# Indirect scatter and gather on the GpSimd queue, a register-indexed weight load on the sync queue, and the semaphores that tie them into the start-up phase

A Trainium2 kernel in raw Bass, reviewed for correctness before it was run.

## The reference

~~~python
import numpy as np
import jax
import jax.numpy as jnp
def _softmax(x, axis=-1):
    return jax.nn.softmax(x, axis=axis)
def _gelu(x):
    return jax.nn.gelu(x, approximate=True)
def _silu(x):
    return jax.nn.silu(x)
def _sigmoid(x):
    return jax.nn.sigmoid(x)
def _layernorm(x, axis=-1, eps=1e-05):
    m = jnp.mean(x, axis=axis, keepdims=True)
    v = jnp.var(x, axis=axis, keepdims=True)
    return (x - m) / jnp.sqrt(v + eps)
def _scatter_add(tgt, idx, src, axis=0):
    return tgt.at[idx].add(src)
def _segment_sum(src, seg, n):
    return jax.ops.segment_sum(src, seg, n)
kernel_name = 'mk_xattn_ffn_d2_seqx_r4_0a30f8'
def setup_inputs(seed: int=0):
    np.random.seed(seed)
    _w = jnp.asarray
    def _rec_inputs():
        import jax
        import jax.numpy as jnp
        _rk = jax.random.key(seed)
        x = -0.0002928 + 1 * jax.random.normal(jax.random.fold_in(_rk, 1), (16, 112, 256), jnp.float32)
        _lenS = 112 - jax.random.randint(jax.random.fold_in(_rk, 7), (16,), 0, max(1, 112 // 4) + 1, jnp.int32)
        _lenS2 = 375 - jax.random.randint(jax.random.fold_in(_rk, 8), (16,), 0, max(1, 375 // 4) + 1, jnp.int32)
        _ctx_1024P = jax.random.normal(jax.random.fold_in(_rk, 11), (16, 16, 256), jnp.float32)
        _ctx_1024c = jax.random.dirichlet(jax.random.fold_in(_rk, 511), 0.3 * jnp.ones((16,), jnp.float32), (16, 375))
        _ctx_1024t = jnp.einsum('bsk,bkd->bsd', _ctx_1024c, _ctx_1024P)
        _ctx_1024t = _ctx_1024t * jax.lax.rsqrt(jnp.mean(jnp.square(_ctx_1024t)) + 1e-12) * 0.953939
        ctx_1024 = -1.39393e-06 + 0.999914 * (_ctx_1024t + 0.3 * jax.random.normal(jax.random.fold_in(_rk, 611), (16, 375, 256), jnp.float32))
        _validS = jnp.arange(112)[None, :] < _lenS[:, None]
        _validS2 = jnp.arange(375)[None, :] < _lenS2[:, None]
        _causal = jnp.tril(jnp.ones((112, 112), dtype=bool))
        mask_BxS_bk1 = jnp.broadcast_to(_validS[:, :], (16, 112))
        return (x, ctx_1024, mask_BxS_bk1)
    x, ctx_1024, mask_BxS_bk1 = _rec_inputs()
    def _L0_xattn_setup():
        import jax, jax.numpy as jnp
        import numpy as np
        HEADS = 16
        DIM_HEAD = 64
        SCALE = DIM_HEAD ** (-0.5)
        key = jax.random.key(seed)
        ks = jax.random.split(key, 7)
        b, n, m, d = (2, 512, 512, 256)
        inner = HEADS * DIM_HEAD
        patch_embed = jax.random.normal(ks[0], (b, n, d), dtype=jnp.float32)
        pixel_embed = jax.random.normal(ks[1], (b, m, d), dtype=jnp.float32)
        s = 1.0 / np.sqrt(d)
        Wq = jax.random.normal(ks[2], (d, inner), dtype=jnp.float32) * s
        Wk = jax.random.normal(ks[3], (d, inner), dtype=jnp.float32) * s
        Wv = jax.random.normal(ks[4], (d, inner), dtype=jnp.float32) * s
        Wo = jax.random.normal(ks[5], (inner, d), dtype=jnp.float32) * (1.0 / np.sqrt(inner))
        bo = jax.random.normal(ks[6], (d,), dtype=jnp.float32) * 0.01
        return {'patch_embed': patch_embed, 'pixel_embed': pixel_embed, 'Wq': Wq, 'Wk': Wk, 'Wv': Wv, 'Wo': Wo, 'bo': bo}
    _L0_xattn_all = _L0_xattn_setup()
    _L0_xattn_in = {k: v for k, v in _L0_xattn_all.items() if k in ('Wq', 'Wk', 'Wv', 'Wo', 'bo')}
    del _L0_xattn_all
    def _L0_ffn_setup():
        import jax, jax.numpy as jnp
        import numpy as np
        D_MODEL = 256
        HIDDEN = 1024
        N_ROUTING = 2
        key = jax.random.key(seed)
        ks = jax.random.split(key, 10)
        s = 0.02
        x = jax.random.normal(ks[0], (4, 1024, D_MODEL), dtype=jnp.float32)
        gate_w = jax.random.normal(ks[1], (N_ROUTING, D_MODEL), dtype=jnp.float32) * s
        w1 = jax.random.normal(ks[2], (N_ROUTING, D_MODEL, HIDDEN), dtype=jnp.float32) * s
        b1 = jax.random.normal(ks[3], (N_ROUTING, HIDDEN), dtype=jnp.float32) * s
        w2 = jax.random.normal(ks[4], (N_ROUTING, HIDDEN, D_MODEL), dtype=jnp.float32) * s
        b2 = jax.random.normal(ks[5], (N_ROUTING, D_MODEL), dtype=jnp.float32) * s
        sw1 = jax.random.normal(ks[6], (D_MODEL, HIDDEN), dtype=jnp.float32) * s
        sb1 = jax.random.normal(ks[7], (HIDDEN,), dtype=jnp.float32) * s
        sw2 = jax.random.normal(ks[8], (HIDDEN, D_MODEL), dtype=jnp.float32) * s
        sb2 = jax.random.normal(ks[9], (D_MODEL,), dtype=jnp.float32) * s
        return {'x': x, 'gate_w': gate_w, 'w1': w1, 'b1': b1, 'w2': w2, 'b2': b2, 'sw1': sw1, 'sb1': sb1, 'sw2': sw2, 'sb2': sb2}
    _L0_ffn_all = _L0_ffn_setup()
    _L0_ffn_in = {k: v for k, v in _L0_ffn_all.items() if k in ('gate_w', 'w1', 'b1', 'w2', 'b2', 'sw1', 'sb1', 'sw2', 'sb2')}
    del _L0_ffn_all
    def _L1_xattn_setup():
        import jax, jax.numpy as jnp
        import numpy as np
        B, S, D = (16, 512, 256)
        NEG_BIG = 1000000000.0
        key0 = jax.random.key(seed)
        kq, kk, kv, km = jax.random.split(key0, 4)
        query = jax.random.normal(kq, (B, S, D), dtype=jnp.float32)
        key = jax.random.normal(kk, (B, S, D), dtype=jnp.float32)
        value = jax.random.normal(kv, (B, S, D), dtype=jnp.float32)
        mask = jax.random.randint(km, (B, S), 0, 2).astype(jnp.bool_)
        return {'query': query, 'key': key, 'value': value, 'mask': mask}
    _L1_xattn_all = _L1_xattn_setup()
    _L1_xattn_in = {k: v for k, v in _L1_xattn_all.items() if k in ()}
    del _L1_xattn_all
    def _L1_ffn_setup():
        import jax, jax.numpy as jnp
        import numpy as np
        EPS = 1e-05
        key = jax.random.key(seed)
        kx, kw, kb = jax.random.split(key, 3)
        B, S, K, N = (8, 2048, 256, 256)
        x = jax.random.normal(kx, (B, S, K), dtype=jnp.float32)
        W = jax.random.normal(kw, (N, K), dtype=jnp.float32) * 0.02
        weight_scale = jnp.maximum(jnp.max(jnp.abs(W), axis=1, keepdims=True) / 127.0, EPS)
        weight_int8 = jnp.clip(jnp.round(W / weight_scale), -128, 127).astype(jnp.int8)
        bias = jax.random.normal(kb, (N,), dtype=jnp.float32) * 0.01
        return {'x': x, 'weight_int8': weight_int8, 'weight_scale': weight_scale, 'bias': bias}
    _L1_ffn_all = _L1_ffn_setup()
    _L1_ffn_in = {k: v for k, v in _L1_ffn_all.items() if k in ('weight_int8', 'weight_scale', 'bias')}
    del _L1_ffn_all
    return {'x': x, 'ctx_1024': ctx_1024, 'mask_BxS_bk1': mask_BxS_bk1, 'L0_xattn_Wq': _L0_xattn_in['Wq'], 'L0_xattn_Wk': _L0_xattn_in['Wk'], 'L0_xattn_Wv': _L0_xattn_in['Wv'], 'L0_xattn_Wo': _L0_xattn_in['Wo'], 'L0_xattn_bo': _L0_xattn_in['bo'], 'L0_ffn_gate_w': _L0_ffn_in['gate_w'], 'L0_ffn_w1': _L0_ffn_in['w1'], 'L0_ffn_b1': _L0_ffn_in['b1'], 'L0_ffn_w2': _L0_ffn_in['w2'], 'L0_ffn_b2': _L0_ffn_in['b2'], 'L0_ffn_sw1': _L0_ffn_in['sw1'], 'L0_ffn_sb1': _L0_ffn_in['sb1'], 'L0_ffn_sw2': _L0_ffn_in['sw2'], 'L0_ffn_sb2': _L0_ffn_in['sb2'], 'L1_ffn_weight_int8': _L1_ffn_in['weight_int8'], 'L1_ffn_weight_scale': _L1_ffn_in['weight_scale'], 'L1_ffn_bias': _L1_ffn_in['bias']}
def reference(x, ctx_1024, mask_BxS_bk1, L0_xattn_Wq, L0_xattn_Wk, L0_xattn_Wv, L0_xattn_Wo, L0_xattn_bo, L0_ffn_gate_w, L0_ffn_w1, L0_ffn_b1, L0_ffn_w2, L0_ffn_b2, L0_ffn_sw1, L0_ffn_sb1, L0_ffn_sw2, L0_ffn_sb2, L1_ffn_weight_int8, L1_ffn_weight_scale, L1_ffn_bias):
    import jax
    import jax.numpy as jnp
    def _L0_xattn_ref(patch_embed, pixel_embed, Wq, Wk, Wv, Wo, bo):
        import jax, jax.numpy as jnp
        import numpy as np
        HEADS = 16
        DIM_HEAD = 64
        SCALE = DIM_HEAD ** (-0.5)
        b, n, _ = patch_embed.shape
        h, dh = (HEADS, DIM_HEAD)
        q = patch_embed @ Wq
        k = pixel_embed @ Wk
        v = pixel_embed @ Wv
        q = q.reshape(b, n, h, dh)
        k = k.reshape(b, -1, h, dh)
        v = v.reshape(b, -1, h, dh)
        sim = jnp.einsum('bihd,bjhd->bhij', q, k) * SCALE
        attn = jax.nn.softmax(sim, axis=-1)
        out = jnp.einsum('bhij,bjhd->bihd', attn, v)
        out = out.reshape(b, n, h * dh)
        return out @ Wo + bo
    def _L0_ffn_ref(x, gate_w, w1, b1, w2, b2, sw1, sb1, sw2, sb2):
        import jax, jax.numpy as jnp
        import numpy as np
        D_MODEL = 256
        HIDDEN = 1024
        N_ROUTING = 2
        B, S, D = x.shape
        xf = x.reshape(-1, D)
        gate_scores = xf @ gate_w.T
        gate_probs = jax.nn.softmax(gate_scores, axis=-1)
        top1 = jnp.argmax(gate_probs, axis=-1)
        one_hot = jax.nn.one_hot(top1, N_ROUTING, dtype=xf.dtype)
        masked = xf[None, :, :] * one_hot.T[:, :, None]
        h = jax.nn.relu(jnp.einsum('end,edh->enh', masked, w1) + b1[:, None, :])
        expert_out = jnp.einsum('enh,ehd->end', h, w2) + b2[:, None, :]
        routing_output = expert_out.sum(axis=0)
        shared = jax.nn.relu(xf @ sw1 + sb1) @ sw2 + sb2
        return (routing_output + shared).reshape(B, S, D)
    def _L1_xattn_ref(query, key, value, mask):
        import jax, jax.numpy as jnp
        import numpy as np
        B, S, D = (16, 512, 256)
        NEG_BIG = 1000000000.0
        d = query.shape[-1]
        scale = 1.0 / jnp.sqrt(jnp.asarray(d, dtype=query.dtype))
        e = jnp.einsum('bid,bjd->bij', query, key) * scale
        m = mask.astype(query.dtype)[:, :, None]
        e = e - (1.0 - m) * NEG_BIG
        a = jax.nn.softmax(e, axis=-1)
        return jnp.einsum('bij,bjd->bid', a, value)
    def _L1_ffn_ref(x, weight_int8, weight_scale, bias):
        import jax, jax.numpy as jnp
        import numpy as np
        EPS = 1e-05
        B, S, K = x.shape
        x2 = x.reshape(-1, K)
        x_scale = jnp.maximum(jnp.abs(x2).max() / 127.0, EPS)
        x_int8 = jnp.clip(jnp.round(x2 / x_scale), -128, 127).astype(jnp.int8)
        acc_i32 = jax.lax.dot_general(x_int8, weight_int8.T, dimension_numbers=(((1,), (0,)), ((), ())), preferred_element_type=jnp.int32)
        out = acc_i32.astype(jnp.float32) * x_scale * weight_scale.T
        out = out + bias
        return out.reshape(B, S, -1)
    x = x + _L0_xattn_ref(_layernorm(x, axis=-1), ctx_1024, L0_xattn_Wq, L0_xattn_Wk, L0_xattn_Wv, L0_xattn_Wo, L0_xattn_bo)
    x = x + _L0_ffn_ref(_layernorm(x, axis=-1), L0_ffn_gate_w, L0_ffn_w1, L0_ffn_b1, L0_ffn_w2, L0_ffn_b2, L0_ffn_sw1, L0_ffn_sb1, L0_ffn_sw2, L0_ffn_sb2)
    x = x + _L1_xattn_ref(_layernorm(x, axis=-1), ctx_1024, ctx_1024, mask_BxS_bk1)
    x = x + _L1_ffn_ref(_layernorm(x, axis=-1), L1_ffn_weight_int8, L1_ffn_weight_scale, L1_ffn_bias)
    return x
_drawn_inputs = setup_inputs
def setup_inputs(seed=0):
    import zlib
    import numpy as np
    out = dict(_drawn_inputs(seed))
    spreads = {}
    factors = {'L0_xattn_bo': 5.261,
     'L0_ffn_b1': 6.048,
     'L0_ffn_sb1': 7.82,
     'L0_ffn_sb2': 3.414,
     'L1_ffn_bias': 7.477}
    for name, (base, spread) in spreads.items():
        noise = np.random.default_rng([zlib.crc32(name.encode()), seed]).standard_normal(out[name].shape)
        drawn = base * np.exp(spread * noise) if base else spread * noise
        out[name] = jnp.asarray(drawn.astype(out[name].dtype))
    for name, factor in factors.items():
        out[name] = (out[name] * factor).astype(out[name].dtype)
    return out
~~~

## The kernel before

This version passed the check below.

Parts that the change does not touch are left out, as marked.

~~~python
from contextlib import ExitStack
import concourse.bass as bass
from concourse import mybir
F32 = mybir.dt.float32
F32R = mybir.dt.float32r
BF16 = mybir.dt.bfloat16
I8 = mybir.dt.int8
U8 = mybir.dt.uint8
I32 = mybir.dt.int32
ALU = mybir.AluOpType
ACT = mybir.ActivationFunctionType
AX = mybir.AxisListType
P = 128
LN_EPS = 1e-5
QUANT_EPS = 1e-5
NEG_BIG = 1e9
QMAX = 127.0
ROUND_MAGIC = 1.5 * 2.0 ** 23
RSQRT_MAGIC = float(0x5F3759DF)
NORM_OPS = 13
def split_products(pairs):
    (a_hi, a_lo), (b_hi, b_lo) = pairs
# ... lines 23 to 25 left out
def build_program(nc, x, ctx_t, ctx_n, row_mask, wq, wk, wv, wo, bo, gate, ffn_up, ffn_b1, ffn_down, ffn_b2,
                  w_int8, w_scale, q_bias, out):
    S, B, D = x.shape
    KT = D // P
    C = ctx_n.shape[1]
    CP = C + C % 2
    JT = 3
    CJ = C // JT
    INNER = wq.shape[2]
    DH = 64
    H = INNER // DH
    HH = H // 2
    PAIRS = HH // 2
    HID = ffn_up.shape[3]
    MT = HID // P
    SCALE = DH ** -0.5
    XSCALE = D ** -0.5
    assert JT * CJ == C and CJ <= P and S <= P and INNER == 2 * 512 and H * S <= 4 * 512
    GB = 4
    NG = B // GB
    GT = GB * S
    STAGES = 3 * MT
    SHARED, EXPERT0, EXPERT1 = 0, 1, 2
    SMALL_LOADS = 7
    QUAD = 4
    with ExitStack() as ctx:
        def sb(name, shape, dt=F32, stack=ctx):
            return stack.enter_context(nc.sbuf_tensor(name, shape, dt))
        def sem(name):
            return ctx.enter_context(nc.semaphore(name))
        bank = [ctx.enter_context(nc.psum_tensor(f"bank{i}", [P, 512], F32)) for i in range(8)]
# ... lines 57 to 78 left out
        gate_diff = sb("gate_diff", [P, KT])
        gate_rep = sb("gate_rep", [P, KT, P])
        mask_words = sb("mask_words", [S, B // 4], I32)
        mask_u8 = mask_words[:, :].bitcast(U8)
        mask_bias = sb("mask_bias", [S, B])
        neg_max = sb("neg_max", [S, HH])
# ... lines 85 to 94 left out
        with ExitStack() as shared:
            wo_hi, wo_lo = (sb(f"wo_{n}", [P, H // 2, D], F32R, shared) for n in ("hi", "lo"))
        stage = [sb(f"stage{i}", [P, 2048]) for i in range(2)]
        up_hi, up_lo, down_hi, down_lo = {}, {}, {}, {}
        def ffn_weights(e, stack):
# ... lines 100 to 104 left out
        with ExitStack() as attn:
# ... lines 106 to 109 left out
            ctx_hi, ctx_lo = (sb(f"ctx_{n}", [P, KT, CP], F32R, attn) for n in ("hi", "lo"))
            k_parts, q_parts = [None, None], [None, None]
            k_parts[0] = sb("k_parts0", [P, 2, PAIRS, CP], F32R, attn)
            q_parts[0] = sb("q_parts0", [P, 2, PAIRS, S], F32R, attn)
# ... lines 114 to 122 left out
        ring_more = [sb(f"ring_more{i}", [P, JT * D + KT * CP]) for i in range(2)]
        ring = [stage[0][:, :], stage[1][:, :], ring_more[0][:, :], ring_more[1][:, :]]
        ring_n = [r[0:CJ, 0:JT * D].rearrange("p (j d) -> p j d", j=JT) for r in ring]
        ring_t = [r[:, JT * D:JT * D + KT * CP].rearrange("p (k c) -> p k c", k=KT) for r in ring]
        with ExitStack() as ffn:
# ... lines 128 to 135 left out
            ffn_weights(EXPERT1, ffn)
        spare = [r[:, JT * D + KT * CP:] for r in stage]
        energy = [r[0:S, 0:C] for r in spare]
        attn_p = energy
# ... lines 140 to 152 left out
        ratio_shift = sb("ratio_shift", [S, B])
        mean_rstd = sb("mean_rstd", [S, B])
        result = [r[0:S, 0:GB * D] for r in ring]
        x_loaded = [sem(f"x_loaded{i}") for i in range(2)]
        small_loaded = sem("small_loaded")
        bo_loaded = sem("bo_loaded")
        ws_loaded = sem("ws_loaded")
        wq_loaded = [sem(f"wq_loaded{c}") for c in range(2)]
        wo_loaded = sem("wo_loaded")
        half_loaded = [sem(f"half_loaded{i}") for i in range(4)]
        stage_loaded = [sem(f"stage_loaded{i}") for i in range(2)]
        weights_hi = sem("weights_hi")
        weights_split = sem("weights_split")
        ctx_loaded = sem("ctx_loaded")
        ctx_rounded = sem("ctx_rounded")
        ctx_split = sem("ctx_split")
        consts = sem("consts")
        pool_step = sem("pool_step")
        xn_ready = [sem(f"xn_ready{i}") for i in range(3)]
        xn_turned = [sem(f"xn_turned{i}") for i in range(3)]
        xn_t_ready = [sem(f"xn_t_ready{i}") for i in range(3)]
        bo_added = sem("bo_added")
        proj_ready = [sem(f"proj_ready{i}") for i in range(2)]
        proj_used = [sem(f"proj_used{i}") for i in range(2)]
        hi_ready = sem("hi_ready")
        scores_ready = sem("scores_ready")
        max_ready = sem("max_ready")
        exp_ready = sem("exp_ready")
        rcp_ready = sem("rcp_ready")
        probs_ready = sem("probs_ready")
        turned_ready = sem("turned_ready")
        probs_t_ready = [sem(f"probs_t_ready{i}") for i in range(2)]
        heads_ready = sem("heads_ready")
        heads_t_ready = sem("heads_t_ready")
        heads_split = sem("heads_split")
        wo_rounded = sem("wo_rounded")
        wo_split = sem("wo_split")
        wo_ready = sem("wo_ready")
        x_added = sem("x_added")
        gate_step = sem("gate_step")
        gate_ready = sem("gate_ready")
        not_one_ready = sem("not_one_ready")
        xs_step = sem("xs_step")
        xs_ready = sem("xs_ready")
        up_ready = sem("up_ready")
        relu_ready = sem("relu_ready")
        hid_rounded = sem("hid_rounded")
        hid_ready = sem("hid_ready")
        down_ready = sem("down_ready")
        y_ready = sem("y_ready")
        y_turned = sem("y_turned")
        y_added = sem("y_added")
        ring_n_loaded = [sem(f"ring_n_loaded{i}") for i in range(4)]
        ring_t_loaded = [sem(f"ring_t_loaded{i}") for i in range(4)]
        energy_ready = sem("energy_ready")
        masked_ready = sem("masked_ready")
        neg_ready = sem("neg_ready")
        p2_ready = sem("p2_ready")
        p2_turned = sem("p2_turned")
        p2_t_ready = sem("p2_t_ready")
        rcp2_ready = sem("rcp2_ready")
        mix_ready = sem("mix_ready")
        x2_added = sem("x2_added")
        scale_step = sem("scale_step")
        all_max = sem("all_max")
        extreme_step = sem("extreme_step")
        mask_ready = sem("mask_ready")
        ratio_ready = sem("ratio_ready")
        clip_ready = sem("clip_ready")
        own_ratio_ready = sem("own_ratio_ready")
        clipped = sem("clipped")
        query_ready = sem("query_ready")
        xi_turned = sem("xi_turned")
        xi_t_ready = sem("xi_t_ready")
        acc_ready = sem("acc_ready")
        scaled_ready = sem("scaled_ready")
        bias_added = sem("bias_added")
        result_ready = [sem(f"result_ready{i}") for i in range(NG)]
        vector_result_ready = sem("vector_result_ready")
        out_stored = sem("out_stored")
        block = ctx.enter_context(nc.Block())
        Q_UNIT, K_UNIT, V_UNIT = 0, 1, 5
        WO_STEP = 4
        NORM_STEP = 6
        TURN_Y_STAGE, UPDATE_STAGE, STATS_STAGE, MOMENTS_STAGE, RSTD_STAGE, NORMAL_STAGE = 1, 2, 3, 4, 5, 8
        GATE_STAGE, TURN_GROUP_STAGE = 7, 9
        PROJECT_STAGE, SUM_STAGE, NORM2_STAGE, TOKENS_STAGE = 0, 1, 2, 10
        ATTEND_STAGES = (11, 13, 15, 17)
        def attending(n, step):
            return [j for j, start in enumerate(ATTEND_STAGES) if start + step == n]
        def attention_banks(j, tail):
            return (bank[2 + j % 2], bank[4 + j % 2], bank[6 + j % 2]) if tail else (bank[5], bank[6], bank[7])
        def gate_bank(g):
            return bank[1] if isinstance(g, int) and g == 0 else bank[5]
        def unit_count(f, k):
            return 4 * f + k // 2 + 1
        def hi_count(f, k):
            return 5 * f + k + 1
        def halves(b, last):
            return [(0, 2 * b, True, b), (1, 2 * b + 1, not last, b + 1)]
        SCORE_BANKS, HEADS_BANK, TURN_BANK, SUM_BANK, TOKENS_BANK = bank[2:6], bank[6], bank[7], bank[0], bank[1]
        def turn_bank(i, project):
            return TURN_BANK if project or i % 2 == 0 else bank[0]
        PIECES = []
        for c in range(2):
            for src, hi, lo in ((wk, wk_hi, wk_lo), (wv, wv_hi, wv_lo)):
                half = slice(512 * c, 512 * c + 512)
                PIECES.append((src[:, :, half], hi[:, :, half], lo[:, :, half],
                               stage[len(PIECES) % 2][:, 1024 * c:1024 * c + 1024]
                               .rearrange("p (a b) -> p a b", a=KT)))
        FFN_PIECE = len(PIECES)
        for e in range(3):
            for src, hi, lo in ((ffn_up[e], up_hi[e], up_lo[e]), (ffn_down[e], down_hi[e], down_lo[e])):
                PIECES.append((src, hi[:, :, :], lo[:, :, :], stage[len(PIECES) % 2][:, :]
                               .rearrange("p (a b) -> p a b", a=src.shape[1])))
        EXPERT_PIECE = FFN_PIECE + 2
        SPLIT_STAGES = (4, 6, 10, 12)
        VECTOR_RATIOS = (2, 2, 1, 1)
        VECTOR_SUMS = [(2, 1), (3, 1)]
        @block.sync
        def _(eng):
            def load_piece(i):
                src, _, _, place = PIECES[i]
                if i >= FFN_PIECE:
                    eng.wait_ge(weights_split, i - 1)
                eng.dma_start(place, src).then_inc(half_loaded[i] if i < FFN_PIECE else stage_loaded[i % 2], 16)
            def load_wq(c):
                half = slice(512 * c, 512 * c + 512)
                eng.dma_start(wq_sb[:, :, half], wq[:, :, half]).then_inc(wq_loaded[c], 16)
            eng.dma_start(x_all[:, 0:GB, :], x[:, 0:GB, :]).then_inc(x_loaded[0], 16)
            eng.wait_ge(consts, 1)
            eng.dma_start(ctx_raw[:, :, 0:C], ctx_t[0]).then_inc(ctx_loaded, 16)
            load_piece(0)
            load_wq(0)
            load_piece(1)
            load_piece(2)
            load_wq(1)
            eng.dma_start(bo_row[:, :], bo.rearrange("(a n) -> a n", a=1).broadcast_to([S, D])) \
               .then_inc(bo_loaded, 16)
            load_piece(3)
            eng.dma_start(x_all[:, GB:B, :], x[:, GB:B, :]).then_inc(x_loaded[1], 16)
            eng.wait_ge(ctx_split, 1)
            eng.dma_start(ctx_raw[:, :, 0:C], ctx_t[1]).then_inc(ctx_loaded, 16)
            eng.dma_start(wo_sb[:, :, :], wo).then_inc(wo_loaded, 16)
            def batch(b):
                eng.wait_ge(ctx_split, b + 2)
                eng.dma_start(ctx_raw[:, :, 0:C], ctx_t[b + 2]).then_inc(ctx_loaded, 16)
            load_piece(FFN_PIECE)
            load_piece(FFN_PIECE + 1)
            batch(0)
            eng.dma_start(b1_col[:, :, :], ffn_b1).then_inc(small_loaded, 16)
            eng.dma_start(b2_part[:, :, :], ffn_b2).then_inc(small_loaded, 16)
            eng.dma_start(gate_in[:, :, :], gate).then_inc(small_loaded, 16)
            eng.dma_start(mask_words[:, :], row_mask).then_inc(small_loaded, 16)
            eng.dma_start(wi_words[:, :, :], w_int8).then_inc(small_loaded, 16)
            for j in range(2):
                eng.dma_start(qb_row[:, j, :], q_bias.rearrange("(a n) -> a n", a=1).broadcast_to([S, D])) \
                   .then_inc(small_loaded, 16)
            with eng.Fori(1, B - 2) as b:
                batch(b)
            eng.wait_ge(wo_ready, 2 * B)
            for i in range(EXPERT_PIECE, len(PIECES)):
                load_piece(i)
            for j in range(2):
                eng.dma_start(ws_row[:, j * D:(j + 1) * D],
                              w_scale.rearrange("(a n) -> a n", a=1).broadcast_to([S, D])).then_inc(ws_loaded, 16)
            def load_ring_n(b, r):
                eng.dma_start(ring_n[r], ctx_n[b].rearrange("(j p) d -> p j d", j=JT)).then_inc(ring_n_loaded[r], 16)
            def load_ring_t(b, r):
                eng.dma_start(ring_t[r][:, :, 0:C], ctx_t[b]).then_inc(ring_t_loaded[r], 16)
            eng.wait_ge(weights_split, len(PIECES))
            for r in range(4):
                load_ring_t(r, r)
                load_ring_n(r, r)
            with eng.Fori(1, B // 4) as q:
                for r in range(4):
                    eng.wait_ge(energy_ready, 4 * q + r - 3)
                    load_ring_t(4 * q + r, r)
                    eng.wait_ge(mix_ready, 4 * q + r - 3)
                    load_ring_n(4 * q + r, r)
            for i in range(NG):
                for j in range(2):
                    if (i, j) in VECTOR_SUMS:
                        eng.wait_ge(vector_result_ready, VECTOR_SUMS.index((i, j)) + 1)
                    else:
                        eng.wait_ge(result_ready[i], j + 1)
                    b = GB * i + 2 * j
                    eng.dma_start(out[:, b:b + 2, :], result[i][:, 2 * D * j:2 * D * j + 2 * D]
                                  .rearrange("s (g d) -> s g d", g=2)).then_inc(out_stored, 16)
            eng.wait_ge(out_stored, 16 * 2 * NG)
        @block.gpsimd
        def _(eng):
            eng.memset(ctx_raw[:, :, C:CP], 0.0).then_inc(consts, 1)
            eng.memset(ident[:, :], 0.0).then_inc(pool_step, 1)
            eng.memset(ident_b[:, :], 0.0).then_inc(pool_step, 1)
            eng.wait_ge(pool_step, 2)
            eng.affine_select(out=ident[:, :], in_=ident[:, :], compare_op=ALU.not_equal, fill=1.0, base=0,
                              pattern=[[-1, P]], channel_multiplier=1).then_inc(consts, 1)
            eng.affine_select(out=ident_b[:, :], in_=ident_b[:, :], compare_op=ALU.not_equal, fill=1.0, base=0,
                              pattern=[[-1, P]], channel_multiplier=1).then_inc(consts, 1)
            def add_bo(b):
                eng.wait_ge(xn_ready[0], b + 1)
                eng.tensor_tensor(x_all[:, b, :], x_all[:, b, :], bo_row[:, :], ALU.add).then_inc(bo_added, 1)
            def batch(b, last=False):
                for c, u, project, _ in halves(b, last):
                    for s in range(HH):
                        g = HH * u + s
                        if s == 4 and c == 1 and not last:
                            add_bo(b + 1)
                        eng.wait_ge(rcp_ready, g + 1)
                        eng.tensor_tensor(probs[s][:, :], probs[s][:, :], row_rcp[:, s:s + 1].broadcast_to([S, C]),
                                          ALU.mult).then_inc(probs_ready, 1)
            eng.wait_ge(bo_loaded, 16)
            add_bo(0)
            batch(0)
            with eng.Fori(1, B - 1) as b:
                batch(b)
            batch(B - 1, last=True)
            def add_bias(i):
                for j in range(2):
                    b = GB * i + 2 * j
                    eng.tensor_tensor(x_biased[:, b:b + 2, :], x_all[:, b:b + 2, :], qb_row[:, :, :], ALU.add) \
                       .then_inc(bias_added, 1)
            eng.wait_ge(down_ready, NG)
            for i in range(NG - 1):
                eng.wait_ge(x2_added, GB * (i + 1))
                add_bias(i)
            eng.wait_ge(scale_step, 2)
            eng.partition_all_reduce(abs_all[:, :], abs_row[:, :], S, bass.bass_isa.ReduceOp.max).then_inc(all_max, 1)
            eng.wait_ge(x2_added, B)
            add_bias(NG - 1)
            for i in range(NG):
                for j in range(2):
                    if (i, j) in VECTOR_SUMS:
                        continue
                    eng.wait_ge(scaled_ready, 2 * i + j + 1)
                    eng.wait_ge(bias_added, 2 * i + j + 1)
                    half = result[i][:, 2 * D * j:2 * D * j + 2 * D]
                    eng.tensor_tensor(half, half, x_biased[:, GB * i + 2 * j:GB * i + 2 * j + 2, :]
                                      .rearrange("s a d -> s (a d)"), ALU.add).then_inc(result_ready[i], 1)
        @block.scalar
        def _(eng):
            def piece_hi(i):
                _, hi, _, place = PIECES[i]
                if i < FFN_PIECE:
                    eng.wait_ge(half_loaded[i], 16)
                else:
                    eng.wait_ge(stage_loaded[i % 2], 16 * ((i - FFN_PIECE) // 2 + 1))
                eng.activation(hi, place, ACT.Copy).then_inc(weights_hi, 1)
            def tokens_out(which, b, psum):
                eng.wait_ge(xn_turned[which], b + 1)
                eng.activation(xn_t[:, :, b, :], psum[:, 0:KT * S].rearrange("p (k s) -> p k s", k=KT), ACT.Copy) \
                   .then_inc(xn_t_ready[which], 1)
            def unit(f, k, cf):
                eng.wait_ge(proj_ready[k % 2], unit_count(f, k))
                if k == Q_UNIT:
                    ps = bank[0][:, 0:PAIRS * S].rearrange("p (a s) -> p a s", a=PAIRS)
                    eng.activation(q_parts[cf][:, 0], ps, ACT.Copy, scale=SCALE).then_inc(hi_ready, 1)
                elif k < V_UNIT:
                    eng.activation(k_parts[cf][:, 0, k - K_UNIT, :], bank[k % 2][:, 0:CP], ACT.Copy) \
                       .then_inc(hi_ready, 1)
                else:
                    eng.activation(v_sb[cf][:, k - V_UNIT, :], bank[k % 2][0:CJ, :], ACT.Copy) \
                       .then_inc(proj_used[k % 2], 1)
            def heads_out(u):
                eng.wait_ge(heads_ready, HH * (u + 1))
                eng.activation((heads_t if isinstance(u, int) and u == 0 else heads_hi)[:, :, :],
                               HEADS_BANK[:, 0:PAIRS * S].rearrange("p (a s) -> p a s", a=PAIRS), ACT.Copy) \
                   .then_inc(heads_t_ready, 1)
            def probs_out(visit, i, project):
                eng.wait_ge(turned_ready, QUAD * visit + i + 1)
                eng.activation(probs_t[i][:, :, :], turn_bank(i, project)[0:CJ, 0:JT * S]
                               .rearrange("p (j s) -> p j s", j=JT), ACT.Copy).then_inc(probs_t_ready[1], 1)
            def round_ctx(b):
                eng.wait_ge(ctx_loaded, 16 * (b + 1))
                eng.activation(ctx_hi[:, :, :], ctx_raw[:, :, :], ACT.Copy).then_inc(ctx_rounded, 1)
            def exponential(visit, v, i):
                r = QUAD * v + i
                eng.wait_ge(max_ready, QUAD * visit + i + 1)
                eng.activation(probs[r][:, :], SCORE_BANKS[i][0:S, 0:C], ACT.Exp,
                               bias=neg_max[:, r:r + 1], accum_out=row_sum[:, r:r + 1]).then_inc(exp_ready, 1)
            def batch(b, first=False, last=False):
                for c, u, project, _ in halves(b, last):
                    for v in range(2):
                        visit = 2 * u + v
                        turning = not (first and c == 0 and v == 0)
                        if project and c == 1 and v == 0:
                            eng.wait_ge(proj_ready[1], unit_count(u, 7))
                            round_ctx(b + 1)
                        exponential(visit, v, 0)
                        exponential(visit, v, 1)
                        exponential(visit, v, 2)
                        if project:
# ... lines 446 to 457 left out
                        if first and v == 1:
                            piece_hi(FFN_PIECE + c)
                        if project:
                            unit(u + 1, QUAD * v + 3, 1 - c)
# ... lines 462 to 465 left out
                        if first and c == 1 and v == 1:
                            eng.wait_ge(weights_split, FFN_PIECE + 2)
                            eng.wait_ge(wo_loaded, 16)
                            eng.activation(wo_hi[:, :, :], wo_sb[:, :, :], ACT.Copy).then_inc(wo_rounded, 1)
# ... lines 470 to 497 left out
            def masked(t, j, tail=False):
# ... lines 499 to 502 left out
                eng.activation(energy[j % 2], attention_banks(j, tail)[0][0:S, 0:C], ACT.Identity,
                               scale=XSCALE, bias=mask_bias[:, bass.ds(t, 1)]).then_inc(masked_ready, 1)
            def soft(t, j):
                eng.wait_ge(neg_ready, t + 1)
# ... lines 507 to 579 left out
        def _(eng):
            def piece_lo(i):
                _, hi, lo, place = PIECES[i]
                eng.wait_ge(weights_hi, i + 1)
                eng.tensor_tensor(lo, place, hi.bitcast(F32), ALU.subtract).then_inc(weights_split, 1)
            def ctx_rest(b):
                eng.wait_ge(ctx_rounded, b + 1)
# ... lines 587 to 590 left out
            def norm_moments(norm, j):
                eng.bn_aggr(norm.moments[:, j, :], norm.stats[:, j, :]).then_inc(norm.step, 1)
            def norm_op(norm, base, i, cols):
                var, half, term, bits, rstd = (t[:, cols] for t in (norm.var, norm.half, norm.term, norm.bits,
                                                                    norm.rstd))
                if i != 1:
                    eng.wait_ge(norm.step, base + i)
                if i == 0:
                    o = eng.tensor_scalar(var, norm.moments[:, cols, 1], LN_EPS, None, ALU.add)
                elif i == 1:
                    o = eng.tensor_scalar(half, norm.moments[:, cols, 1], LN_EPS, -0.5, ALU.add, ALU.mult)
                elif i == 2:
                    o = eng.tensor_scalar(bits, var.bitcast(I32), 1, None, ALU.arith_shift_right)
                elif i == 3:
                    o = eng.tensor_scalar(bits, bits, -1.0, RSQRT_MAGIC, ALU.mult, ALU.add)
# ... lines 606 to 611 left out
                o.then_inc(norm.step, 1)
            def norm_batches(norm, base, first, n):
                for b in range(first, first + n):
                    norm_stats(norm, b, b)
                eng.wait_ge(norm.step, base + n)
                for b in range(first, first + n):
                    norm_moments(norm, b)
                for i in range(NORM_OPS):
                    norm_op(norm, base + 2 * n, i, slice(first, first + n))
                eng.wait_ge(norm.step, base + 2 * n + NORM_OPS)
            def normalise(which, norm, b, j, dest):
                return eng.tensor_scalar(dest, x_all[:, b, :], norm.moments[:, j, 0:1],
                                         norm.rstd[:, bass.ds(j, 1)], ALU.subtract, ALU.mult) \
                          .then_inc(xn_ready[which], 1)
            eng.wait_ge(x_loaded[0], 16)
# ... lines 627 to 664 left out
            def split_shared(g):
                src = xn_t[:, :, bass.ds(GB * g, GB), :].rearrange("p k b s -> p k (b s)")
                eng.tensor_copy(xs_hi[SHARED][:, :, :], src).then_inc(xs_step, 1)
                eng.wait_ge(xs_step, 3 * g + 1)
                eng.tensor_tensor(xs_lo[SHARED][:, :, :], src, xs_hi[SHARED][:, :, :].bitcast(F32), ALU.subtract) \
                   .then_inc(xs_ready, 1)
            def choose_experts(g):
                eng.wait_ge(gate_ready, g + 1)
                eng.tensor_scalar(not_one[:, :], gate_bank(g)[:, 0:GT], 0.0, None, ALU.is_le).then_inc(not_one_ready, 1)
            def batch(b, first=False, last=False):
                for c, u, project, bf in halves(b, last):
                    for v in range(2):
# ... lines 677 to 719 left out
                        if first and v == 1:
                            piece_lo(FFN_PIECE + c)
                        if project and v == 0:
                            unit_lo(u + 1, 3, 1 - c)
# ... lines 724 to 737 left out
            def norm1_steps(n):
                base, rest = 2 * GB + 2 * NORM_OPS, B - GB
                if n == 1:
                    eng.wait_ge(x_loaded[1], 16)
# ... lines 742 to 744 left out
                if n == 7:
                    eng.wait_ge(norm1.step, base + rest)
                    for b in range(GB, B):
                        norm_moments(norm1, b)
                if 8 <= n <= 12:
                    for i in range(3 * (n - 8), min(3 * (n - 8) + 3, NORM_OPS)):
                        norm_op(norm1, base + 2 * rest, i, slice(GB, B))
                if n == 13:
                    eng.wait_ge(norm1.step, base + 2 * rest + NORM_OPS)
            norm_batches(norm1, 2 + NORM_OPS, 1, GB - 1)
            unit_lo(0, 0, 0)
# ... lines 756 to 768 left out
            eng.tensor_tensor(b2_col[:, :], b2_col[:, :], b2_part[:, 2, :], ALU.add).then_inc(gate_step, 1)
            eng.tensor_copy(gate_rep[:, :, :], gate_diff[:, :].rearrange("p (k a) -> p k a", a=1)
                            .broadcast_to([P, KT, P])).then_inc(gate_step, 1)
            eng.tensor_scalar(mask_bias[:, :], mask_u8, 1.0, NEG_BIG, ALU.subtract, ALU.mult).then_inc(mask_ready, 1)
# ... lines 773 to 776 left out
            def finish_attention(n):
                base = (2 + NORM_OPS) * (B - 1)
                if n == SUM_STAGE:
                    x_update(B - 1, 2 * B - 1, bank[7])
                    eng.wait_ge(x_added, 2 * B)
                    norm_stats(norm2, 0, B - 1)
                    eng.wait_ge(norm2.step, base + 1)
                    norm_moments(norm2, 0)
                if NORM2_STAGE <= n < NORM2_STAGE + 3:
                    done = 5 * (n - NORM2_STAGE)
                    for i in range(done, min(done + 5, NORM_OPS)):
                        norm_op(norm2, base + 2, i, slice(0, 1))
                if n == NORM2_STAGE + 3:
                    eng.wait_ge(norm2.step, base + 2 + NORM_OPS)
                    normalise(1, norm2, B - 1, 0, xn[1])
            def mask_expert0(g):
# ... lines 793 to 818 left out
            def largest_x(t, e):
                eng.tensor_reduce(extreme[:, e, bass.ds(t, 1)], x_all[:, t, :], AX.X, (ALU.max, ALU.min)[e]) \
                   .then_inc(extreme_step, 1)
            def last_stats(t):
# ... lines 823 to 871 left out
            def norm3_steps(g, n):
                base = (2 * GB + NORM_OPS) * g
                if n == STATS_STAGE:
                    for j in range(GB):
# ... lines 876 to 879 left out
                if RSTD_STAGE <= n < NORMAL_STAGE:
                    for i in range(5 * (n - RSTD_STAGE), min(5 * (n - RSTD_STAGE) + 5, NORM_OPS)):
                        norm_op(norm3, base + 2 * GB, i, slice(0, GB))
                if n == NORMAL_STAGE:
                    eng.wait_ge(norm3.step, base + 2 * GB + NORM_OPS)
                    for j in range(GB):
                        normalise(2, norm3, GB * g + j, j, xn[j])
            def y_update(g):
                for i in range(2):
                    eng.wait_ge(y_turned, 2 * g + i + 1)
                    xg = x_all[:, bass.ds(GB * g + 2 * i, 2), :]
                    eng.tensor_tensor(xg, xg, bank[6 + i][0:S, :].rearrange("s (b d) -> s b d", b=2), ALU.add) \
                       .then_inc(y_added, 1)
# ... lines 893 to 949 left out
            for dest, per_token in ((ratio_scale, norm4.rstd), (ratio_shift, mean_rstd[:, :])):
                eng.tensor_scalar(dest[:, :], per_token, x_scale_rcp[:, 0:1], None, ALU.mult) \
                   .then_inc(scale_step, 1)
            def own_ratios(i):
# ... lines 954 to 998 left out
        def _(eng):
# ... lines 1000 to 1004 left out
            def unit(f, k, cf, bf):
# ... lines 1006 to 1015 left out
                else:
# ... lines 1017 to 1019 left out
                    for kt in range(KT):
# ... lines 1021 to 1025 left out
                        else:
# ... lines 1027 to 1029 left out
                            dest = bank[k % 2][0:CJ, :]
                        for wp, ap in split_products((w, a)):
                            m = eng.matmul(dest, wp, ap, start=(n == 0), stop=(n == 3 * KT - 1))
                            n += 1
                m.then_inc(proj_ready[k % 2], 1)
# ... lines 1035 to 1078 left out
            def project_out(u, c, psum):
# ... lines 1080 to 1086 left out
                else:
# ... lines 1088 to 1090 left out
                    for p in range(PAIRS):
                        w = [t[:, p, :] for t in (heads_hi, heads_lo)]
                        a = [t[:, PAIRS * c + p, :] for t in (wo_hi, wo_lo)]
                        for wp, ap in split_products((w, a)):
                            m = eng.matmul(out_bank, wp, ap, start=(n == 0), stop=(n == 3 * PAIRS - 1))
                            n += 1
                m.then_inc(wo_ready, 1)
            def gate_difference(g):
                for k in range(KT):
                    m = eng.matmul(gate_bank(g)[:, 0:GT], gate_rep[:, k, :],
                                   xn_t[:, k, bass.ds(GB * g, GB), :].rearrange("p b s -> p (b s)"),
                                   start=(k == 0), stop=(k == KT - 1))
                m.then_inc(gate_ready, 1)
            def batch(b, first=False, last=False):
                for c, u, project, bf in halves(b, last):
                    for v in range(2):
# ... lines 1107 to 1117 left out
                        for i in range(QUAD):
# ... lines 1119 to 1121 left out
                            if project:
                                if first and c == 0 and k == Q_UNIT:
                                    eng.wait_ge(wq_loaded[1], 16)
                                if first and c == 0 and k == K_UNIT:
                                    eng.wait_ge(weights_split, 3)
                                if first and c == 0 and k == V_UNIT:
                                    eng.wait_ge(weights_split, 4)
                                if k == 0 and positive(u - 1):
                                    eng.wait_ge(x_added, u - 1)
# ... lines 1131 to 1151 left out
            unit(0, 0, 0, 0)
            eng.wait_ge(weights_split, 1)
            for k in range(K_UNIT, V_UNIT):
                unit(0, k, 0, 0)
            eng.wait_ge(weights_split, 2)
            for k in range(V_UNIT, 8):
                unit(0, k, 0, 0)
# ... lines 1159 to 1177 left out
            def down(g, n):
# ... lines 1179 to 1182 left out
                if isinstance(g, int) and g == 0 and m == 0 and e > 0:
                    eng.wait_ge(weights_split, FFN_PIECE + 2 + 2 * e)
                for k in range(KT):
                    w = [t[e][:, m, k * P:(k + 1) * P] for t in (down_hi, down_lo)]
                    for i, (wp, ap) in enumerate(split_products((w, (hid_hi[n % 3][:, :], hid_lo[n % 3][:, :])))):
                        mm = eng.matmul(bank[3 + k][:, 0:GT], wp, ap, start=(n == 0 and i == 0),
                                        stop=(n == STAGES - 1 and i == 2))
                if n == STAGES - 1:
# ... lines 1191 to 1234 left out
            def feed_forward(g, first=False, last=False):
                for n in range(STAGES):
                    e, m = divmod(n, MT)
                    if m == 0:
                        eng.wait_ge(xs_ready, 3 * g + e + 1)
                        if isinstance(g, int) and g == 0:
                            eng.wait_ge(weights_split, FFN_PIECE + 1 + 2 * e)
                    if positive(STAGES * g + n - 2):
                        eng.wait_ge(relu_ready, STAGES * g + n - 2)
                    i = 0
                    for k in range(KT):
                        w = [t[e][:, k, m * P:(m + 1) * P] for t in (up_hi, up_lo)]
                        for wp, ap in split_products((w, (xs_hi[e][:, k, :], xs_lo[e][:, k, :]))):
                            mm = eng.matmul(bank[n % 3][:, 0:GT], wp, ap, start=(i == 0), stop=(i == 3 * KT - 1))
                            i += 1
                    mm.then_inc(up_ready, 1)
# ... lines 1251 to 1319 left out
def kernel(**inputs):
# ... lines 1321 to 1331 left out
    laid = {
# ... lines 1333 to 1341 left out
        "gate": rows(np.asarray(inputs["L0_ffn_gate_w"]).T),
        "ffn_up": np.stack([rows(inputs["L0_ffn_sw1"])] + [rows(w) for w in np.asarray(inputs["L0_ffn_w1"])]),
        "ffn_b1": np.stack([np.asarray(inputs["L0_ffn_sb1"])] + list(np.asarray(inputs["L0_ffn_b1"])))
        .reshape(3, -1, P).transpose(2, 0, 1),
# ... lines 1346 to 1354 left out
    for name, a in laid.items():
        a = np.ascontiguousarray(a)
        arrays[f"in_{name}"] = a
        args.append(nc.dram_tensor(f"in_{name}", a.shape, mb.dt.from_np(a.dtype), kind="ExternalInput").ap())
    s, b, d = laid["x"].shape
    args.append(nc.dram_tensor("out_0", (s, b, d), mb.dt.float32, kind="ExternalOutput").ap())
# ... lines 1361 to 1364 left out
~~~

## The change

The change exercises three mechanisms inside the working kernel: an indirect DMA scatter to a DRAM scratch tensor, an indirect gather back, and a DMA whose DRAM source is chosen by an index loaded from SBUF into a register. It borrows `mask_words` and `gate_rep` before their real contents arrive, and `stage[0]` between two of its pieces, so it needs no new SBUF. Four new semaphores order the new steps, and the rest of the program is meant to compute the same output as before.

~~~diff
--- before.py
+++ after.py
@@ -229,8 +229,13 @@
         bias_added = sem("bias_added")
         result_ready = [sem(f"result_ready{i}") for i in range(NG)]
         vector_result_ready = sem("vector_result_ready")
         out_stored = sem("out_stored")
+        idx_t = mask_words[:, 0:1]
+        junk = gate_rep[:, 0, 0:32]
+        junk2 = gate_rep[:, 1, 0:32]
+        scratch = nc.dram_tensor("scratch", (112, 32), F32, kind="Internal").ap()
+        test_step, test_dma, test_dma2, test_dma3 = sem("test_step"), sem("test_dma"), sem("test_dma2"), sem("test_dma3")
         block = ctx.enter_context(nc.Block())
         Q_UNIT, K_UNIT, V_UNIT = 0, 1, 5
         WO_STEP = 4
         NORM_STEP = 6
@@ -296,8 +301,14 @@
             eng.dma_start(wo_sb[:, :, :], wo).then_inc(wo_loaded, 16)
             def batch(b):
                 eng.wait_ge(ctx_split, b + 2)
                 eng.dma_start(ctx_raw[:, :, 0:C], ctx_t[b + 2]).then_inc(ctx_loaded, 16)
+            eng.wait_ge(test_step, 2)
+            e_val = eng.wait_ge(test_dma2, 16)
+            eng.wait_ge(weights_split, FFN_PIECE)
+            e_val = eng.value_load(idx_t[1:2, 0:1], min_val=0, max_val=1)
+            eng.dma_start(stage[0][:, :], ffn_up[bass.ds(e_val, 1)].rearrange("a p k n -> p (a k n)")).then_inc(test_dma3, 16)
+            eng.wait_ge(test_dma3, 16)
             load_piece(FFN_PIECE)
             load_piece(FFN_PIECE + 1)
             batch(0)
             eng.dma_start(b1_col[:, :, :], ffn_b1).then_inc(small_loaded, 16)
@@ -361,8 +372,15 @@
                             add_bo(b + 1)
                         eng.wait_ge(rcp_ready, g + 1)
                         eng.tensor_tensor(probs[s][:, :], probs[s][:, :], row_rcp[:, s:s + 1].broadcast_to([S, C]),
                                           ALU.mult).then_inc(probs_ready, 1)
+            eng.iota(idx_t[0:S, :], pattern=[[1, 1]], base=0, channel_multiplier=1).then_inc(test_step, 1)
+            eng.memset(junk[:, :], 3.0).then_inc(test_step, 1)
+            eng.wait_ge(test_step, 2)
+            eng.indirect_dma_start(scratch[:, :], bass.IndirectOffsetOnAxis(idx_t[0:S, 0:1], 0), junk[0:S, :], None).then_inc(test_dma, 16)
+            eng.wait_ge(test_dma, 16)
+            eng.indirect_dma_start(junk2[0:S, :], None, scratch[:, :], bass.IndirectOffsetOnAxis(idx_t[0:S, 0:1], 0)).then_inc(test_dma2, 16)
+            eng.wait_ge(test_dma2, 16)
             eng.wait_ge(bo_loaded, 16)
             add_bo(0)
             batch(0)
             with eng.Fori(1, B - 1) as b:
~~~

## The check

The check is the build for the chip, then a run in the instruction-level simulator with its race detector on. The run must end, and the outputs must be finite and agree with the reference within bounds. The ways it can end:

A. it passes
B. a data race: two accesses to the same memory (SBUF, PSUM or DRAM) that nothing orders, a PSUM bank conflict among them
C. a semaphore race: a wait that different increments can meet, or an increment or clear that is not ordered with a wait and can change what the wait sees
D. deadlock or hang: instructions wait on each other for ever, whether the build finds the cycle, the simulator stops, or the run times out
E. NaN or inf turns up in an output or on the way
F. wrong values: finite, but they differ from the reference by more than the check allows
G. a read of memory that was never written or still holds another tile's data, or an access out of bounds
H. the build refuses the kernel: no space, an operand or instruction that the hardware rules do not allow, or a check of the builder such as low-precision accumulation
I. the chip stops the program with an error

## The review, before the run

The new code must leave no trace in the borrowed buffers, must be ordered against their real users, and must use instruction forms the builder accepts.

**`stage[0]`, the largest borrowed buffer.** The register-indexed load writes all 2048 columns. Pieces 0 and 2 occupied columns 0:1024 and 1024:2048 of this tensor.
- Their readers are `piece_hi` on scalar and `piece_lo` on vector. `piece_lo(i)` waits `weights_hi` at `i + 1` and then increments `weights_split`.
- `eng.wait_ge(weights_split, FFN_PIECE)` with FFN_PIECE = 4 therefore covers every reader of pieces 0 to 3.
- `load_piece(FFN_PIECE)` rewrites `stage[0]` only after `eng.wait_ge(test_dma3, 16)`, so the write after write is ordered. Its consumer waits on `stage_loaded[0]`, which the new DMA does not increment.

**Deadlock from the earlier wait on 4.** Previously `load_piece(4)` waited for 3 and `load_piece(5)` for 4. Only the load of piece 4 used to be issued between those waits. The counted handoff between `piece_hi` and `piece_lo` processes pieces in order, so the split of piece 3 cannot need piece 4. All loads for pieces 0 to 3, `ctx_t[0]`, `ctx_t[1]` and `wo` are issued before the new block. The GpSimd sequence waits only on its own `test_step`, `test_dma` and `test_dma2`, so no cycle forms.

**`mask_words`, seen as `idx_t`.** The iota writes 112 rows of column 0. Both indirect DMAs read them after `test_step` reaches 2. Sync waits on `test_step` and `test_dma2` before `value_load`.
- The real mask DMA is issued later on sync, so the index reads by the GpSimd DMAs come before it.
- The write after the `value_load` read rests on sync program order. The loaded register feeds a DMA that is issued and waited for before the mask load, which makes this sound if register loads block the sequencer.

**`gate_rep`, seen as `junk` and `junk2`.** The memset covers 128 partitions by 32 columns, and the gather writes 112 rows. The vector `tensor_copy(gate_rep[:, :, :], ...)` overwrites the whole tensor.
- That copy derives from `gate_in`, which arrives on `small_loaded`. Those loads are issued by sync after `test_dma2`, so the order holds transitively.
- The exact vector wait is in omitted lines, but it must already cover `gate_in`. There are still seven small loads, matching `SMALL_LOADS = 7`.

**DRAM scratch.** The indices are 0 to 111 and unique, so the scatter writes every row of the 112 by 32 tensor. The gather follows `eng.wait_ge(test_dma, 16)`, so there is no unordered read and no unwritten row. The scatter's source rows come from the completed memset.

**Semaphore counts.** `test_step` gets exactly two increments, and both waits ask for 2. Each of `test_dma`, `test_dma2` and `test_dma3` gets one increment of 16 and is waited at 16. None sits in a loop. The visible list holds about a hundred semaphores, so four more stay below the 256 on the core, of which some are reserved.

**Shapes and index.** `idx_t[1:2, 0:1]` holds 1, within `min_val=0, max_val=1` and the three entries of `ffn_up`. The source slice is (1, 128, 2, 1024), and the rearrange gives (128, 2048), matching `stage[0]` in shape and in fp32. The merge includes a size-one axis, which should be harmless. The indirect DMAs are on GpSimd, where the skill's page "DMA: Bandwidth & Descriptors" places them.

**Numerics.** Nothing new reaches an arithmetic operand. Every borrowed byte that is later read is overwritten first.

**Least trusted place.** Builder acceptance of the indirect DMAs and of `value_load` deserves the least trust. In the shown code, all earlier DMAs came from sync. If the hidden program setup had cut down the reserve for software descriptors too far, the GpSimd DMAs could be refused. The second doubt is how the race detector treats the `value_load` read before the mask DMA.

Chances: A 66%, B 8%, C 3%, D 4%, E 1%, F 2%, G 3%, H 11%, I 2%.

Forecast: A

## The result

The version passed the check.

## An earlier try

An earlier version of this change failed with a data race:

~~~text
RaceCondition: Single-core race (core 0)
WRITE(ctx_hi) without proper synchronization with prior op READ(idx_t) that updates None to 16, but this WRITE only waited on None >= 0.
Prior Instruction I-217 :  PL DMACopy out=[dt.float32@scratch_set:[[32, 256], [1, 32]]] in=[dt.float32@junk_set:[[32, 112], [1, 32]], dt.int32@idx_t_set:[[1, 112], [1, 1]], R[Pool_last_index_215]] queue=qPoolDynamic mode=Copy oob_is_err=True cce_op=AluOpType.bypass single_packet=False ant_dge_precooked=False  update:S[test_dma]+=16
Current Instruction I-419 : ACT Activation wait:S[ctx_loaded]>=16 out=[dt.float32r@ctx_hi_set:[[752, 128], [1, 752]]] in=[dt.float32@ctx_raw_set:[[752, 128], [1, 752]], 0, 1, 0] func=ActivationFunctionType.Copy  update:S[ctx_rounded]++1
~~~

From that version to this one:

~~~diff
--- before.py
+++ after.py
@@ -224,22 +224,22 @@
         query_ready = sem("query_ready")
         xi_turned = sem("xi_turned")
         xi_t_ready = sem("xi_t_ready")
         acc_ready = sem("acc_ready")
         scaled_ready = sem("scaled_ready")
         bias_added = sem("bias_added")
         result_ready = [sem(f"result_ready{i}") for i in range(NG)]
         vector_result_ready = sem("vector_result_ready")
         out_stored = sem("out_stored")
-        scratch = nc.dram_tensor("scratch", (256, 32), F32, kind="Internal").ap()
-        idx_t = sb("idx_t", [P, 1], I32)
-        junk = sb("junk", [P, 32])
-        junk2 = sb("junk2", [P, 32])
+        idx_t = mask_words[:, 0:1]
+        junk = gate_rep[:, 0, 0:32]
+        junk2 = gate_rep[:, 1, 0:32]
+        scratch = nc.dram_tensor("scratch", (112, 32), F32, kind="Internal").ap()
         test_step, test_dma, test_dma2, test_dma3 = sem("test_step"), sem("test_dma"), sem("test_dma2"), sem("test_dma3")
         block = ctx.enter_context(nc.Block())
         Q_UNIT, K_UNIT, V_UNIT = 0, 1, 5
         WO_STEP = 4
         NORM_STEP = 6
         TURN_Y_STAGE, UPDATE_STAGE, STATS_STAGE, MOMENTS_STAGE, RSTD_STAGE, NORMAL_STAGE = 1, 2, 3, 4, 5, 8
         GATE_STAGE, TURN_GROUP_STAGE = 7, 9
         PROJECT_STAGE, SUM_STAGE, NORM2_STAGE, TOKENS_STAGE = 0, 1, 2, 10
         ATTEND_STAGES = (11, 13, 15, 17)
@@ -297,18 +297,20 @@
             load_piece(3)
             eng.dma_start(x_all[:, GB:B, :], x[:, GB:B, :]).then_inc(x_loaded[1], 16)
             eng.wait_ge(ctx_split, 1)
             eng.dma_start(ctx_raw[:, :, 0:C], ctx_t[1]).then_inc(ctx_loaded, 16)
             eng.dma_start(wo_sb[:, :, :], wo).then_inc(wo_loaded, 16)
             def batch(b):
                 eng.wait_ge(ctx_split, b + 2)
                 eng.dma_start(ctx_raw[:, :, 0:C], ctx_t[b + 2]).then_inc(ctx_loaded, 16)
             eng.wait_ge(test_step, 2)
+            e_val = eng.wait_ge(test_dma2, 16)
+            eng.wait_ge(weights_split, FFN_PIECE)
             e_val = eng.value_load(idx_t[1:2, 0:1], min_val=0, max_val=1)
             eng.dma_start(stage[0][:, :], ffn_up[bass.ds(e_val, 1)].rearrange("a p k n -> p (a k n)")).then_inc(test_dma3, 16)
             eng.wait_ge(test_dma3, 16)
             load_piece(FFN_PIECE)
             load_piece(FFN_PIECE + 1)
             batch(0)
             eng.dma_start(b1_col[:, :, :], ffn_b1).then_inc(small_loaded, 16)
             eng.dma_start(b2_part[:, :, :], ffn_b2).then_inc(small_loaded, 16)
             eng.dma_start(gate_in[:, :, :], gate).then_inc(small_loaded, 16)
@@ -365,19 +367,19 @@
             def batch(b, last=False):
                 for c, u, project, _ in halves(b, last):
                     for s in range(HH):
                         g = HH * u + s
                         if s == 4 and c == 1 and not last:
                             add_bo(b + 1)
                         eng.wait_ge(rcp_ready, g + 1)
                         eng.tensor_tensor(probs[s][:, :], probs[s][:, :], row_rcp[:, s:s + 1].broadcast_to([S, C]),
                                           ALU.mult).then_inc(probs_ready, 1)
-            eng.iota(idx_t[:, :], pattern=[[1, 1]], base=0, channel_multiplier=1).then_inc(test_step, 1)
+            eng.iota(idx_t[0:S, :], pattern=[[1, 1]], base=0, channel_multiplier=1).then_inc(test_step, 1)
             eng.memset(junk[:, :], 3.0).then_inc(test_step, 1)
             eng.wait_ge(test_step, 2)
             eng.indirect_dma_start(scratch[:, :], bass.IndirectOffsetOnAxis(idx_t[0:S, 0:1], 0), junk[0:S, :], None).then_inc(test_dma, 16)
             eng.wait_ge(test_dma, 16)
             eng.indirect_dma_start(junk2[0:S, :], None, scratch[:, :], bass.IndirectOffsetOnAxis(idx_t[0:S, 0:1], 0)).then_inc(test_dma2, 16)
             eng.wait_ge(test_dma2, 16)
             eng.wait_ge(bo_loaded, 16)
             add_bo(0)
             batch(0)
~~~

## Which parts matter

Each of these was run through the same check:

- the change without its part at lines 300 to 300 (from `load_piece(FFN_PIECE)`) of the kernel before: passed the check
- the change without its part at lines 365 to 365 (from `eng.wait_ge(bo_loaded, 16)`) of the kernel before: deadlocked ("DeadlockException: Deadlock detected! / simulate(): machine quiescent with 24 timeline(s) still parked — deadlock: /   core 0 I-1341: parked on SemWait { wait: SyncWait { sync_type: semaphore, id: 118, ant_name: Some("weights_hi"), wait_mode: sem_ge_imm, wait_value: Some(5), wait_reg: None }, receive_overhead_ns: 7 }")

## Why

**`mask_words` and `gate_rep` keep their bytes to the end of the kernel.** The earlier try shows why this matters. There, `idx_t`, `junk` and `junk2` were fresh `sb(...)` tensors declared after the `shared`, `attn` and `ffn` stacks had closed. The error pairs a READ of `idx_t` by the scatter with a WRITE of `ctx_hi` by scalar's `round_ctx`. Here the two names clash because they share bytes: `ctx_hi` was taken with `sb(f"ctx_{n}", [P, KT, CP], F32R, attn)`, and its space was handed out again after that stack closed. The scalar Activation waited only on `ctx_loaded`, which says nothing about `test_dma`. The passing version uses `mask_words` and `gate_rep`, declared on the outer `ctx` stack ahead of those three stacks. `stage[0]` is different: it is declared after `shared` closed, so it may lie on bytes of `wo_hi` or `wo_lo`. Scalar's write of `wo_hi` waits for `weights_split` at `FFN_PIECE + 2`, which needs piece 4, and piece 4 is loaded after the wait on `test_dma3`.

The iota was also narrowed to `idx_t[0:S, :]`. `mask_words` has only S = 112 rows, so `idx_t[:, :]` would now name the same 112 rows; it meant 128 rows while `idx_t` was its own tensor.

**GpSimd chain.** The iota and the memset bring `test_step` to 2, and GpSimd waits for 2 before the scatter. `eng.wait_ge(test_dma, 16)` stands between the scatter and the gather of `scratch`. Rows 0 to 111 are each written once, so the gather reads no unwritten row.

**`stage[0]`.** Pieces 0 and 2 live there. Vector's `piece_lo(i)` reads the stage, having waited for scalar's `piece_hi(i)`, and then increments `weights_split`. The wait for FFN_PIECE = 4 therefore covers all readers and the loads themselves. `eng.wait_ge(test_dma3, 16)` then keeps the indexed load ahead of `load_piece(FFN_PIECE)`, which puts shared weights over expert 0's. Without the first wait, the indexed load could overwrite pieces 0 and 2 early. Without the second, two DMAs to `stage[0]` would be unordered. Neither was run alone. The earlier try lacked the `weights_split` and `test_dma2` waits as well, but its reported race is elsewhere.

**Handing the buffers back.** Sync issues the mask load and the `gate_in` load only after `test_dma2` reaches 16. `gate_rep` is rebuilt in full by vector from data derived from `gate_in`; the wait on that load is in lines left out. The kernel also passed without the sync part, so in that form some other chain orders the GpSimd accesses before the real writes. A candidate is `batch(0)`, which waits for `ctx_split` at 2. Scalar's second rounding comes in the second half of its first batch, after work that consumes probabilities GpSimd produces after the test block. The run does not show that this is the chain.

**No deadlock.** In code order, sync waits for `test_step` at 2 before `load_piece(FFN_PIECE)`. Before those waits GpSimd has only its constants, and its test block waits only on its own three semaphores, so it always supplies them. Removing the GpSimd part shows the dependence. Sync stops at `test_step`, piece 4 is never loaded, scalar's `piece_hi(4)` waits on `stage_loaded[0]`, and a wait for `weights_hi` at 5 stays parked. That value is what vector's `piece_lo(4)` asks for. The full version's wait for `weights_split` at 4 is for the splits of pieces 0 to 3, whose loads sync has already issued, and the passing run shows that nothing those splits need lies behind the wait.

**Values.** No borrowed content survives to an arithmetic operand in the printed lines, and the outputs matched.

Not settled: whether each new sync wait is individually needed, and which chain protects `mask_words` when the sync part is absent.

## On a chip

The simulator and its race detector accepted the order between the `value_load` of `idx_t` and the later mask DMA on the same queue. That a register load has finished reading before later DMAs write those bytes on silicon rests here on the code consuming the value first; no chip run is shown. The scatter's indices are unique, as the skill's page "DMA: Bandwidth & Descriptors" requires.

## The review in hindsight

The forecast was right. The deciding steps were the count that "covers every reader of pieces 0 to 3" before `stage[0]` is overwritten, and the finding that GpSimd waits only on its own semaphores. The run without the GpSimd part agrees with the second: sync really does depend on that sequence, and only its presence keeps the start-up moving.

There is one real gap. The review checked the named users of `mask_words` and `gate_rep` but never asked whether other tensors share their addresses. In this kernel scoped stacks are closed and their space is used again, and that is what the earlier try ran into. The check was available in the text: both are declared with the default outer stack, ahead of `with ExitStack() as shared:` and `with ExitStack() as attn:`. The same question stands for `stage[0]`, which is declared after `shared` closes, and the review did not ask it there either.

The review also rested the handback of `mask_words` on the sync waits. That reasoning is sound for this version, but the run without the sync part passed too, so those waits are not the only order there.

## What to carry to other kernels

When a change adds or borrows an SBUF buffer in a kernel with scoped allocation, look at which stack it is taken from and which stacks have already closed: a new name can sit on bytes that another tensor uses in an earlier phase. Then list the borrowed buffer's readers before and writers after, and find a wait for each. When one queue is made to wait on another's new work, check that this work waits on nothing behind the waiter; removing the producer alone turns the wait into a deadlock.
